# A change to a kernel

A Trainium2 kernel in raw Bass. Each change is traced through the code before it is run; then its result is given, and at the end why.

## The inputs

From the reference program:

~~~python
kernel_name = 'mk_xattn_seq_d4_seqx_r8_168a00'
~~~

The reference program's inputs, by name, type and shape:

~~~text
x: float32 [4, 256, 128]
ctx_1024: float32 [4, 256, 128]
pos_BxS2: int32 [4, 256]
L0_xattn_Wq: float32 [128, 128]
L0_xattn_bq: float32 [128]
L0_xattn_Wk: float32 [128, 128]
L0_xattn_Wv: float32 [128, 128]
L0_xattn_bv: float32 [128]
L0_xattn_Wo: float32 [128, 128]
L0_xattn_bo: float32 [128]
L1_xattn_attn_qkv_w: float32 [128, 384]
L1_xattn_attn_qkv_b: float32 [384]
L1_xattn_attn_proj_w: float32 [128, 128]
L1_xattn_attn_proj_b: float32 [128]
L1_xattn_crs_qkv_w: float32 [128, 384]
L1_xattn_crs_qkv_b: float32 [384]
L1_xattn_crs_proj_w: float32 [128, 128]
L1_xattn_crs_proj_b: float32 [128]
L1_xattn_mlp_fc1_w: float32 [128, 512]
L1_xattn_mlp_fc1_b: float32 [512]
L1_xattn_mlp_fc2_w: float32 [512, 128]
L1_xattn_mlp_fc2_b: float32 [128]
L1_xattn_ada_w: float32 [128, 1152]
L1_xattn_ada_b: float32 [1152]
L2_xattn_W_qkv: float32 [384, 128]
L2_xattn_b_qkv: float32 [384]
L2_xattn_W_o: float32 [128, 128]
L2_xattn_b_o: float32 [128]
L2_xattn_ln_gamma: float32 [128]
L2_xattn_ln_beta: float32 [128]
L3_xattn_Wq: float32 [128, 128]
L3_xattn_bq: float32 [128]
L3_xattn_Wk: float32 [128, 128]
L3_xattn_bk: float32 [128]
L3_xattn_Wv: float32 [128, 128]
L3_xattn_bv: float32 [128]
L3_xattn_Wo: float32 [128, 128]
L3_xattn_bo: float32 [128]
L3_xattn_ln_gamma: float32 [128]
L3_xattn_ln_beta: float32 [128]
~~~

## The kernel

This version passes the check below. Parts that the changes do not touch are left out, as marked.

~~~python
from contextlib import ExitStack
import numpy as np
import concourse.bass as bass
import concourse.mybir as mybir
F32 = mybir.dt.float32
BF16 = mybir.dt.bfloat16
I32 = mybir.dt.int32
ALU = mybir.AluOpType
ACT = mybir.ActivationFunctionType
AX = mybir.AxisListType
B, T, D = 4, 256, 128
H, DH = 16, 8
P = 128
NT = T // P
PAIRS = H // 2
SCALE = float(DH) ** -0.5
PHASES = 5
UNITS = PHASES * B
MAX_POS = 512
POS_CHUNKS = MAX_POS // P
PARTS = 3
SLOTS = ((0, 2), (1, 1), (2, 0), (0, 1), (1, 0), (0, 0))
# ... lines 23 to 28 stand in the diff
W_NAMES = ["q0", "q0r", "k0", "k0r", "v0", "o0",
           "q1", "k1", "v1", "o1", "q2", "k2", "v2", "o2",
           "fc1a", "fc1b", "fc1c", "fc1d", "fc2a", "fc2b", "fc2c", "fc2d",
           "ada0", "ada1", "ada2", "ada3", "ada4", "ada5", "ada6", "ada7", "ada8",
           "q3", "k3", "v3", "o3", "q4", "k4", "v4", "o4"]
W_AT = {n: i for i, n in enumerate(W_NAMES)}
W_GROUPS = (("q0", "o0"), ("q1", "fc2d"), ("ada0", "ada8"), ("q3", "o4"))
# ... lines 36 to 39 left out
R_AT = {n: i for i, n in enumerate(R_NAMES)}
# ... lines 41 to 43 left out
    return phase in (1, 2)
def n_banks(u):
    return PAIRS if halves(u // B) else 2 * PAIRS
def n_chunks(u):
    return PAIRS // 2 if halves(u // B) else PAIRS
def finish_steps(u):
    phase = u // B
    steps = ["unstack", "heads_t", "out_proj"]
    if phase < 4:
        steps.append("norm_t")
# ... lines 54 to 126 stand in the diff
    order = {}
    seen = {}
    for st in steps:
        assert st not in order, st
        order[st] = seen.get(st[0], 0)
        seen[st[0]] = order[st] + 1
    def no(*step):
        return order[step]
    with ExitStack() as ctx:
        def sb(name, shape, dt=F32):
            return ctx.enter_context(nc.sbuf_tensor(name, shape, dt))
        def sem(name):
            return ctx.enter_context(nc.semaphore(name))
# ... lines 140 to 161 left out
        q_f = sb("q_f", [P, 2, 2, T])
        rope_a = sb("rope_a", [P, T])
        rope_b = sb("rope_b", [P, T])
        split_r = sb("split_r", [P, 2, T])
        q_parts = sb("q_parts", [P, 2, PARTS, T], BF16)
        k_parts = sb("k_parts", [P, 2, PARTS, 2, T], BF16)
# ... lines 168 to 174 stand in the diff
        probs = sb("probs", [P, 4, CHUNK])
        pos_i = probs[:, 0, :].bitcast(I32)
        pos_neg = probs[:, 1, :]
# ... lines 178 to 181 left out
        heads_t = sb("heads_t", [P, T])
        base = sb("base", [P, 2, NT, D])
        base_mlp = sb("base_mlp", [P, 2, NT, D])
        gated = sb("gated", [P, NT, D])
        stats = sb("stats", [P, NT, 6])
        mean_var = sb("mean_var", [P, NT, 2])
        var_eps = sb("var_eps", [P, NT])
        minus_half = sb("minus_half", [P, NT])
        rstd = sb("rstd", [P, NT])
        normed = sb("normed", [P, NT, D])
        hidden = sb("hidden", [P, 4, T])
        ps_max = [ctx.enter_context(nc.psum_tensor(f"ps_max{i}", [P, BANK], F32)) for i in range(2)]
        ps_score = [ctx.enter_context(nc.psum_tensor(f"ps_score{i}", [P, CHUNK], F32)) for i in range(2)]
        ps_heads = ctx.enter_context(nc.psum_tensor("ps_heads", [P, BANK], F32))
        ps_small = ctx.enter_context(nc.psum_tensor("ps_small", [P, BANK], F32))
# ... lines 197 to 199 left out
        ctx_loaded = sem("ctx_loaded")
        src_loaded = sem("src_loaded")
        x_loaded = sem("x_loaded")
        rows_loaded = sem("rows_loaded")
        pos_loaded = sem("pos_loaded")
        q_placed = [sem(f"q_placed{i}") for i in range(STACK_BUFS)]
# ... lines 206 to 214 stand in the diff
        silu_exp = sem("silu_exp")
        silu_ready = sem("silu_ready")
        quant_abs = sem("quant_abs")
        quant_ready = sem("quant_ready")
        gate_bias_ready = sem("gate_bias_ready")
        small_ready = sem("small_ready")
        small_used = sem("small_used")
        max_scored = sem("max_scored")
        max_taken = sem("max_taken")
        max_split = sem("max_split")
        scored = sem("scored")
# ... lines 226 to 231 stand in the diff
        base_ready = sem("base_ready")
        base_mlp_ready = sem("base_mlp_ready")
        x_updated = sem("x_updated")
        mlp_added = sem("mlp_added")
        var_ready = sem("var_ready")
        rstd_ready = sem("rstd_ready")
        norm_ready = sem("norm_ready")
# ... lines 239 to 243 left out
        def V(name):
            return vec[:, V_AT[name]:V_AT[name] + 1]
        def row2(name):
            return rows[:, R_AT[name]:R_AT[name] + 1, :].broadcast_to([P, NT, D])
# ... lines 248 to 251 left out
        def group_of_chunk(n):
# ... lines 253 to 256 left out
            return 4 * u + (n // 2 if n_chunks(u) == 8 else n)
        def until(seq, u):
            return seq[u % STACK_BUFS], u // STACK_BUFS + 1
        def kv_source(u):
# ... lines 261 to 266 stand in the diff
            return x_updated, u - B + 1
        @block.sync
        def _(sp):
            def load_w(g):
                lo, hi = W_AT[W_GROUPS[g][0]], W_AT[W_GROUPS[g][1]] + 1
                sp.dma_start(w[:, lo:hi, :], a["w"][:, lo * D:hi * D].rearrange("p (a b) -> p a b", b=D)
                             ).then_inc(w_loaded[g], 16)
            sp.dma_start(const[:, :], a["const"]).then_inc(const_loaded, 16)
            load_w(0)
            sp.dma_start(src_t[:, :, :], a["x_t"].rearrange("b c t -> c b t")).then_inc(src_loaded, 16)
            sp.dma_start(x[:, :, :, :].rearrange("p b n c -> p (b n) c"),
                         a["x"].rearrange("b (n p) c -> p (b n) c", p=P)).then_inc(x_loaded, 16)
# ... lines 279 to 286 stand in the diff
                    buf = u % STACK_BUFS
                    if u >= STACK_BUFS:
                        sp.wait_ge(scored, chunks_until(u - STACK_BUFS))
                    sp.wait_ge(q_split if kind == "q" else k_split, u + 1)
                    for slot, (q_part, k_part) in enumerate(SLOTS):
                        r = SLOT_ROWS * slot
                        if kind == "q":
                            sp.dma_start(q_stack[r:r + SLOT_ROWS, buf, :, :], q_parts[:, u % 2, q_part, :]
                                         ).then_inc(q_placed[buf], 16)
                        else:
# ... lines 297 to 305 stand in the diff
                    sp.dma_start(q_stack[MAX_ROW:MAX_ROW + MAX_ROWS, u % STACK_BUFS, :, :], max_rows[:, u % 2, :]
                                 ).then_inc(max_placed[u % STACK_BUFS], 16)
                if st[0] == "small" and st[1] == "out_proj" and st[2] // B == PHASES - 1:
                    b = st[2] % B
                    sp.wait_ge(small_used, no(*st) + 1)
                    sp.dma_start(a["out"][b].rearrange("(n p) c -> p n c", p=P), x[:, b, :, :]
                                 ).then_inc(out_stored, 16)
            sp.wait_ge(out_stored, 16 * B)
# ... lines 314 to 357 stand in the diff
                        pool.wait_ge(k_split, u + 1)
                if st[0] == "score" and st[2] == 0:
                    u = st[1]
                    phase, b = divmod(u, B)
                    if phase == 0 and b == 0:
                        pool.wait_ge(x_loaded, 16)
                        pool.wait_ge(rows_loaded, 16)
                    if phase:
                        pool.wait_ge(*new_x(u - B))
                    if phase == 3:
                        pool.wait_ge(mlp_added, b + 1)
                    if u >= 2:
                        pool.wait_ge(*new_x(u - 2))
                    if phase in (1, 2):
                        if u == B:
                            pool.wait_ge(small_used, no("small", "gate", 2 * B - 1) + 1)
                            for g in range(3):
                                bias = rows[:, R_AT[("bo1", "bo2", "bfc2")[g]], :].unsqueeze(1).broadcast_to([P, 2 * B, D])
                                link(nc.gpsimd.tensor_tensor(gate_bias[:, g, :, :], gates[:, :, g, :], bias, ALU.mult))
                        add = gate_bias[:, phase - 1, 2 * b:2 * b + 2, :]
# ... lines 378 to 389 stand in the diff
                    pool.wait_ge(*new_x(u))
                    if b >= 2:
                        pool.wait_ge(mlp_added, b - 1)
                    nc.gpsimd.tensor_tensor(base_mlp[:, b % 2, :, :], x[:, b, :, :], gate_bias[:, 2, 2 * b:2 * b + 2, :],
                                            ALU.add).then_inc(base_mlp_ready, 1)
        @block.tensor
        def _(pe):
            def mm(out, lhs_t, rhs, start=True, stop=True, **k):
                return nc.tensor.matmul(out, lhs_t, rhs, start=start, stop=stop, **k)
            pe.wait_ge(const_loaded, 16)
            for st in steps:
                if st[0] == "max":
                    _, u, i = st
                    n = no(*st)
                    phase = u // B
# ... lines 405 to 411 stand in the diff
                        pe.wait_ge(max_taken, n - 1)
                    out = ps_max[n % 2]
                    if halves(phase):
# ... lines 415 to 426 stand in the diff
                    n = no(*st)
                    phase = u // B
                    buf = u % STACK_BUFS
# ... lines 430 to 435 stand in the diff
                    if halves(phase):
                        for hl in range(4):
                            for s in range(NT):
# ... lines 439 to 452 stand in the diff
                    phase = u // B
                    g, i = divmod(k, 2)
                    first = chunks_until(u) - n_chunks(u)
                    buf = u % STACK_BUFS
                    if k == 0:
                        pe.wait_ge(small_used, no("small", "v", u) + 1)
                        if u:
                            pe.wait_ge(heads_copied, u)
                    if halves(phase):
                        pe.wait_ge(exped, first + k + 1)
                        pr = probs[:, (first + k) % 4, :]
                        for s in range(NT):
                            for j in range(4):
                                h = 4 * k + j
                                col = (j * NT + s) * P
# ... lines 468 to 471 left out
                    else:
                        pe.wait_ge(exped, first + 2 * k + 2)
                        for kt in range(NT):
                            for j in range(4):
                                h = 4 * k + j
                                pr = probs[:, (first + 2 * k + j // 2) % 4, :]
                                col = ((j % 2) * NT + kt) * T
                                last = mm(ps_heads[32 * j:32 * j + 32, g * T:(g + 1) * T],
                                          v_cols[:, buf, kt, h, :], pr[:, col:col + T],
# ... lines 481 to 487 stand in the diff
                    if n:
                        pe.wait_ge(small_used, n)
                    out = ps_small
                    if kind == "rope":
# ... lines 492 to 504 left out
                    elif kind == "gate":
                        last = mm(out[:, 0:3 * D].rearrange("p (a b) -> p a b", a=3), silu_rep[:, u, :],
                                  w[:, W_AT["ada2"]:W_AT["ada8"] + 1:3, :])
                    elif kind == "gamma":
                        pe.wait_ge(quant_abs, 1)
                        pe.wait_ge(dve_const, 2)
                        last = mm(out[:, 0:4], mean_mat[:, :], quant_s[:, 0, :])
                    elif kind in ("q", "k"):
                        if u == 0 and kind == "q":
                            pe.wait_ge(w_loaded[0], 16)
                            pe.wait_ge(src_loaded, 16)
                        if u == 0 and kind == "k":
                            pe.wait_ge(ctx_loaded, 16)
                        if u == B and kind == "q":
                            pe.wait_ge(w_loaded[1], 16)
                        if u == 3 * B and kind == "q":
                            pe.wait_ge(w_loaded[3], 16)
                        if u == 4 * B and kind == "q":
                            pe.wait_ge(quant_ready, 1)
                        src = (src_t if kind == "q" else kv_source(u))[:, b, :]
                        last = mm(out[:, 0:T], W(f"{kind}{phase}"), src)
# ... lines 526 to 568 left out
        def _(act):
# ... lines 570 to 574 left out
            act.wait_ge(ctx_loaded, 16)
# ... lines 576 to 578 left out
            for st in steps:
                if st[0] == "score":
                    _, u, c = st
# ... lines 582 to 587 left out
                elif st[0] == "value" and st[2] == 3:
                    u = st[1]
                    act.wait_ge(valued, 4 * u + 4)
                    if u:
                        act.wait_ge(small_ready, no("small", "unstack", u - 1) + 1)
                    nc.scalar.activation(heads_raw[:, :], ps_heads[:, :], ACT.Copy).then_inc(heads_copied, 1)
                elif st[0] == "small":
                    _, kind, u = st
                    n = no(*st)
                    phase, b = divmod(u, B)
# ... lines 598 to 608 stand in the diff
                            act.wait_ge(v_cleared, u + 1)
                        else:
                            act.wait_ge(valued, 4 * (u - STACK_BUFS) + 4)
                        dst = v_cols[:, u % STACK_BUFS, :, :, :].rearrange("p n (g r) c -> p (n g) r c", g=2)
                        src = ps_small[:, 0:NT * D].rearrange("p (m r c) -> p m r c", m=2 * NT, c=DH)
# ... lines 614 to 616 left out
                        last.then_inc(small_used, 1)
                    elif kind == "heads_t":
                        act.wait_ge(small_ready, n + 1)
                        nc.scalar.activation(heads_t[:, :], ps_small[:, 0:T], ACT.Identity, bias=V(f"bv{phase}")
                                             ).then_inc(small_used, 1)
                    elif kind == "norm_t":
                        act.wait_ge(small_ready, n + 1)
                        if phase == 3:
                            nc.scalar.activation(src_t[:, b, :], ps_small[:, 0:T], ACT.Identity, bias=V("b4"),
                                                 scale=V("g4")).then_inc(small_used, 1)
                        else:
                            for s in range(NT):
                                last = nc.scalar.activation(src_t[:, b, s * P:(s + 1) * P], ps_small[:, s * P:(s + 1) * P],
                                                            ACT.Identity,
                                                            bias=mods[:, 2 * phase, 2 * b + s:2 * b + s + 1],
                                                            scale=mods[:, 2 * phase + 1, 2 * b + s:2 * b + s + 1])
                            last.then_inc(small_used, 1)
                    elif kind in ("fc1_lo", "fc1_hi"):
                        act.wait_ge(small_ready, n + 1)
# ... lines 636 to 639 left out
                        last.then_inc(small_used, 1)
                    elif kind == "x_t":
                        act.wait_ge(small_ready, n + 1)
                        nc.scalar.activation(src_t[:, b, :], ps_small[:, 0:T], ACT.Copy).then_inc(small_used, 1)
        @block.vector
        def _(dve):
            chain = [0]
            def link(ins):
                chain[0] += 1
                ins.then_inc(dve_chain, 1)
                dve.wait_ge(dve_chain, chain[0])
            def place_onehot(b):
                pf = pos_f[:, b * T:(b + 1) * T]
                for c in range(POS_CHUNKS):
# ... lines 654 to 678 stand in the diff
            link(nc.vector.tensor_tensor(rope_rest, tab, rope_parts[:, 0, :], ALU.subtract))
            link(nc.vector.tensor_copy(rope_parts[:, 1, :], rope_rest))
            nc.vector.tensor_tensor(rope_parts[:, 2, :], rope_rest, rope_parts[:, 1, :], ALU.subtract
                                    ).then_inc(rope_split, 1)
            dve.wait_ge(pos_loaded, 16)
            link(nc.vector.tensor_copy(pos_f[:, :], pos_i))
            link(nc.vector.tensor_scalar(pos_neg, pos_f[:, :], 0.0, float(MAX_POS), ALU.is_lt, ALU.mult))
            link(nc.vector.tensor_tensor(pos_f[:, :], pos_f[:, :], pos_neg, ALU.add))
# ... lines 687 to 698 stand in the diff
                dve.wait_ge(silu_exp, 1)
                link(nc.vector.tensor_scalar(silu[:, 1, :], silu[:, 0, :], 1.0, None, ALU.add))
                link(nc.vector.reciprocal(silu[:, 2, :], silu[:, 1, :]))
                link(nc.vector.tensor_tensor(silu[:, 3, :].rearrange("p (b s) -> p b s", b=B), ctx_t[:, :, 0:2],
                                             silu[:, 2, :].rearrange("p (b s) -> p b s", b=B), ALU.mult))
# ... lines 704 to 708 left out
            def quantise():
# ... lines 710 to 720 left out
                nc.vector.tensor_tensor(wt, wt, quant[:, :, :], ALU.add).then_inc(quant_ready, 1)
            for st in steps:
                if st[0] == "max":
                    _, u, i = st
# ... lines 725 to 728 left out
                    if halves(u // B):
                        src = ps_max[n % 2][:, :].rearrange("p (s a k) -> p s a k", s=NT, a=2)
                        dst = neg_max[:, u % 2, :, :, i]
                    else:
                        pair, qt = divmod(i, NT)
                        src = ps_max[n % 2][:, :].rearrange("p (a k) -> p a k", a=2)
                        dst = neg_max[:, u % 2, qt, :, pair]
                    nc.vector.tensor_reduce(dst, src, AX.X, ALU.max, negate=True).then_inc(max_taken, 1)
                    if i == n_banks(u) - 1:
                        dve.wait_ge(max_taken, n + 1)
                        if u >= 2:
                            dve.wait_ge(small_ready, no("small", "max_t", u - 2) + 1)
                        m = neg_max[:, u % 2, :, :, :].rearrange("p n a e -> p (n a) e")
# ... lines 742 to 747 stand in the diff
                    phase, b = divmod(u, B)
                    if kind in ("q", "k") and phase == 0:
                        dve.wait_ge(small_ready, n + 1)
# ... lines 751 to 758 stand in the diff
                                dve.wait_ge(rows_loaded, 32)
                            nc.vector.scalar_tensor_tensor(rope_a[:, :], ps_small[:, 0:T], V("bq0"), cos, ALU.add, ALU.mult)
                            last = nc.vector.scalar_tensor_tensor(rope_b[:, :], ps_small[:, T:2 * T], V("bq0r"), sin,
                                                                  ALU.add, ALU.mult)
# ... lines 763 to 765 left out
                        last.then_inc(small_used, 1)
                        dve.wait_ge(small_used, n + 1)
                        nc.vector.tensor_tensor(q_f[:, u % 2, 0 if kind == "q" else 1, :], rope_a[:, :], rope_b[:, :],
                                                ALU.add).then_inc(roped, 1)
# ... lines 770 to 773 left out
                    elif kind == "mod":
                        dve.wait_ge(small_ready, n + 1)
# ... lines 776 to 778 left out
                        last.then_inc(small_used, 1)
                    elif kind == "gate":
                        dve.wait_ge(small_ready, n + 1)
                        nc.vector.tensor_tensor(gates[:, u, :, :], ps_small[:, 0:3 * D].rearrange("p (a b) -> p a b", a=3),
                                                rows[:, R_AT["gate1"]:R_AT["gate3"] + 1, :], ALU.add).then_inc(small_used, 1)
                    elif kind == "gamma":
                        dve.wait_ge(small_ready, n + 1)
                        nc.vector.tensor_copy(quant_s[:, 1, :], ps_small[:, 0:4]).then_inc(small_used, 1)
                        dve.wait_ge(small_used, n + 1)
                        quantise()
                    elif kind == "max_t":
                        dve.wait_ge(small_ready, n + 1)
                        if u >= 2:
                            s_, n_ = until(max_placed, u - 2)
                            dve.wait_ge(s_, 16 * n_)
                        nc.vector.tensor_copy(max_rows[:, u % 2, :], ps_small16[0:32, 0:T]).then_inc(small_used, 1)
                    elif kind == "unstack":
                        dve.wait_ge(small_ready, n + 1)
                        src = ps_small[:, :].rearrange("p (m e) -> p m e", e=2 * DH)
                        link(nc.vector.reciprocal(inv_sum[:, :], src[:, :, DH]))
                        nc.vector.tensor_tensor(heads[:, :, :].rearrange("p n (h e) -> p (n h) e", e=DH), src[:, :, 0:DH],
                                                inv_sum[:, :].unsqueeze(2).broadcast_to([P, 2 * H, DH]), ALU.mult
                                                ).then_inc(small_used, 1)
                    elif kind == "out_proj":
                        dve.wait_ge(small_ready, n + 1)
# ... lines 804 to 806 left out
                        xb = x[:, b, :, :]
                        if phase in (1, 2):
                            nc.vector.tensor_tensor(gated[:, :, :], ps, gates[:, 2 * b:2 * b + 2, phase - 1, :], ALU.mult
                                                    ).then_inc(small_used, 1)
                            dve.wait_ge(small_used, n + 1)
# ... lines 812 to 830 stand in the diff
                        dve.wait_ge(small_ready, n + 1)
                        dve.wait_ge(base_mlp_ready, b + 1)
                        ps = ps_small[:, 0:NT * D].rearrange("p (n c) -> p n c", n=NT)
                        nc.vector.tensor_tensor(gated[:, :, :], ps, gates[:, 2 * b:2 * b + 2, 2, :], ALU.mult
                                                ).then_inc(small_used, 1)
                        dve.wait_ge(small_used, n + 1)
                        nc.vector.tensor_tensor(x[:, b, :, :], gated[:, :, :], base_mlp[:, b % 2, :, :], ALU.add
                                                ).then_inc(mlp_added, 1)
def host_layout(inp):
    i = {k: np.asarray(v) for k, v in inp.items()}
    par, d, pair = np.meshgrid(np.arange(2), np.arange(DH), np.arange(PAIRS), indexing="ij")
# ... lines 842 to 845 left out
    def col(wt, k):
# ... lines 847 to 850 left out
    for p, n in ((1, "attn"), (2, "crs")):
        qkv, bias = i[f"L1_xattn_{n}_qkv_w"], i[f"L1_xattn_{n}_qkv_b"].reshape(3, D)
# ... lines 853 to 862 left out
    qkv, bias = i["L2_xattn_W_qkv"].T, i["L2_xattn_b_qkv"].reshape(3, D)
# ... lines 864 to 903 left out
~~~

## The check

Each version is built for the chip and then run in the instruction-level simulator with its race detector on. The run must end, and the outputs must be finite and agree with the reference within bounds. A version can fail by a data race, a semaphore race, a deadlock, NaN or inf, wrong values, a read of memory that it has not written, or a refusal by the build. The simulator fills memory that was never written with NaN and refuses most reads of bytes that still belong to an earlier tile. The race detector takes semaphore waits and drains, with what follows from them, as order. Queue order serves between TensorE's matmuls and transposes, except in the row-tile case below; on another engine it does not order a compute instruction's write after an earlier compute instruction's read, whatever the distance. It also counts as data races, when nothing orders them, two engines on one PSUM bank and 32-partition quadrant, reads included; two matmuls from different row tiles of one tiling mode into one bank and quadrant; and two Pool instructions in which different Q7 cores both read or both write the same 16 partitions, the cores being counted from each operand's start partition. A wait on an engine's compute instruction covers its earlier compute instructions. Most reads of SBUF or PSUM bytes last written under another tensor's name are refused, padding included.

## Change 1, to the kernel above

~~~diff
--- before.py
+++ after.py
@@ -23,6 +23,7 @@
 SLOT_ROWS = 2 * DH
 MAX_ROW = SLOT_ROWS * len(SLOTS)
 MAX_ROWS = 4
+SCORE_ROWS = MAX_ROW + MAX_ROWS
 STACK_BUFS = 3
 BANK = 512
 CHUNK = 2 * BANK
@@ -54,73 +55,99 @@
     if phase == 2:
         steps += ["fc1_lo", "fc1_hi", "fc2", "x_t"]
     return steps
+def slot_steps(u):
+    short = u < UNITS and n_chunks(u) < PAIRS
+    mlp = u >= 2 and (u - 2) // B == 2
+    at = []
+    def put(kind, v, when):
+        if 0 <= v < UNITS:
+            at.append((when, kind, v))
+    if mlp and short:
+        names = [("fc1_lo", u - 2), ("fc1_hi", u - 2), ("unstack", u - 1), ("fc2", u - 2), ("heads_t", u - 1), ("x_t", u - 2),
+                 ("out_proj", u - 1), ("q", u + 2), ("k", u + 2), ("max_t", u + 1), ("v", u + 2), ("norm_t", u - 1)]
+        times = [.02, .10, .18, .26, .34, .42, .50, .56, .64, .74, .84, .92]
+    elif mlp:
+        names = [("fc1_lo", u - 2), ("fc1_hi", u - 2), ("unstack", u - 1), ("fc2", u - 2), ("heads_t", u - 1), ("x_t", u - 2),
+                 ("q", u + 2), ("out_proj", u - 1), ("k", u + 2), ("v", u + 2), ("norm_t", u - 1), ("max_t", u + 1)]
+        times = [.02, .06, .12, .16, .22, .27, .32, .37, .42, .50, .60, .80]
+    elif short:
+        names = [("q", u + 2), ("k", u + 2), ("unstack", u - 1), ("v", u + 2), ("heads_t", u - 1), ("out_proj", u - 1),
+                 ("max_t", u + 1), ("norm_t", u - 1)]
+        times = [.00, .08, .18, .28, .36, .48, .66, .80]
+    else:
+        names = [("q", u + 2), ("k", u + 2), ("unstack", u - 1), ("heads_t", u - 1), ("v", u + 2), ("out_proj", u - 1),
+                 ("norm_t", u - 1), ("max_t", u + 1)]
+        times = [.00, .06, .12, .20, .26, .32, .60, .80]
+    mlp_before = {"fc1_lo", "fc1_hi", "fc2", "x_t"}
+    for (kind, v), when in zip(names, times):
+        if kind in mlp_before or 0 <= v < UNITS:
+            if kind == "norm_t" and v // B == 4:
+                continue
+            put(kind, v, when)
+            if kind == "out_proj" and v // B < 4:
+                gap = .06 if not short else .10
+                put("norm", v, when + gap)
+                if v // B == 3:
+                    put("norm2", v, when + 2.5 * gap)
+    if u < 2:
+        at.append((-.01, "rope", u + 2))
+    setup = [("mod", 0)] + [("gate", i) for i in range(2 * B)] + [("gamma", 0)]
+    if u < B:
+        at += [(.44 + .12 * k, *setup[3 * u + k]) for k in range(3) if 3 * u + k < len(setup)]
+    return sorted(at)
 def make_schedule():
     s = []
-    def small(*steps):
-        for kind, u in steps:
-            if 0 <= u < UNITS or kind in ("mod", "gate", "gamma", "rope"):
-                s.append(("small", kind, u))
-    def banks(u, lo, hi):
-        if u < UNITS:
-            n = n_banks(u)
-            s.extend(("max", u, i) for i in range(int(lo * n), int(hi * n)))
-    small(("rope", 0), ("q", 0), ("k", 0), ("v", 0), ("rope", 1), ("q", 1), ("k", 1), ("v", 1))
-    banks(0, 0, 1)
-    small(("max_t", 0))
-    banks(1, 0, .25)
-    setup = [("mod", 0)] + [("gate", i) for i in range(2 * B)] + [("gamma", 0)]
-    for u in range(UNITS + 1):
-        n = n_chunks(u) if u < UNITS else 4
-        at = {}
-        fin = [(k, u - 1) for k in finish_steps(u - 1)] if u >= 1 else []
-        prep = [("q", u + 2), ("k", u + 2), ("v", u + 2)] if u + 2 < UNITS else []
-        late = []
-        if u >= 2 and (u - 2) // B == 2:
-            late = [(k, u - 2) for k in finish_steps(u - 2)[4:]]
+    def small(kind, u):
+        s.append({"norm": ("norm", u, 0), "norm2": ("norm", u, 1)}.get(kind, ("small", kind, u)))
+    for u in range(2):
+        for kind in ("rope", "k", "q", "v"):
+            small(kind, u)
+        if u == 0:
+            s.extend(("max", 0, i) for i in range(n_banks(0)))
+            small("max_t", 0)
+    lead = 0
+    for u in range(UNITS + 2):
+        if u >= UNITS:
+            for _, kind, v in slot_steps(u):
+                small(kind, v)
             if u == UNITS:
-                late = []
-        if u >= 1 and (u - 1) // B == 2:
-            fin = fin[:4]
-        if u == 0:
-            prep = [("rope", 2)] + prep
-        if u == 1:
-            prep = [("rope", 3)] + prep
-        if n == 8:
-            if late:
-                order = {0: late[:2], 1: late[2:3] + fin[:1], 2: late[3:], 3: fin[1:2] + prep[:1],
-                         4: prep[1:2] + fin[2:3], 5: prep[2:], 6: fin[3:]}
+                s.insert(len(s) - sum(1 for _ in slot_steps(u)), ("value", u - 1, 3))
+            continue
+        n = n_chunks(u)
+        main = []
+        nb = n_banks(u + 1) if u + 1 < UNITS else 0
+        left = [("max", u + 1, i) for i in range(lead, nb)]
+        lead = 0
+        ahead = []
+        if u + 2 < UNITS:
+            lead = n_banks(u + 2) // 4 if (u < 2 * B - 2 or u >= 3 * B) else 0
+            ahead = [("max", u + 2, i) for i in range(lead)]
+        body = n * .75
+        for c in range(n):
+            main.append(("score", u, c))
+            if c == 0 and u >= 1:
+                main.append(("value", u - 1, 3))
+            elif n == 8 and c >= 2 and c % 2 == 0:
+                main.append(("value", u, c // 2 - 1))
+            elif n == 4 and c >= 1:
+                main.append(("value", u, c - 1))
+            if c < body:
+                k = -(-len(left) // max(1, int(body) - c))
+                main += left[:k]
+                left = left[k:]
             else:
-                order = {0: prep[:-1], 1: prep[-1:] + fin[:1], 2: fin[1:2], 3: fin[2:3], 5: fin[3:4]}
-            at[6] = [("max_t", u + 1)] + order.pop(6, [])
-            at.update(order)
-        else:
-            if late:
-                at = {0: late[:2] + fin[:1], 1: late[2:] + fin[1:2], 2: prep + fin[2:3],
-                      3: [("max_t", u + 1)] + fin[3:]}
-            else:
-                at = {0: prep[:2] + fin[:1], 1: prep[2:] + fin[1:2], 2: fin[2:3] + [("max_t", u + 1)], 3: fin[3:]}
-        if u < B and setup:
-            for c in range(1, 8):
-                if setup and c % 2 == 0:
-                    at.setdefault(c, [])
-                    at[c] = at[c] + [setup.pop(0)]
-        for c in range(n):
-            if u < UNITS:
-                s.append(("score", u, c))
-            if c < n - 2:
-                banks(u + 1, .25 + .75 * c / (n - 2), .25 + .75 * (c + .5) / (n - 2))
-            if c == 0 and u >= 1:
-                s.append(("value", u - 1, 3))
-            elif u < UNITS and c >= 1:
-                if n == 8 and c % 2 == 0:
-                    s.append(("value", u, c // 2 - 1))
-                if n == 4:
-                    s.append(("value", u, c - 1))
-            small(*at.get(c, []))
-            if c < n - 2:
-                banks(u + 1, .25 + .75 * (c + .5) / (n - 2), .25 + .75 * (c + 1) / (n - 2))
-            else:
-                banks(u + 2, (c - n + 2) * .125, (c - n + 3) * .125)
+                k = -(-len(ahead) // (n - c))
+                main += ahead[:k]
+                ahead = ahead[k:]
+        smalls = slot_steps(u)
+        for i, st in enumerate(main):
+            s.append(st)
+            while smalls and smalls[0][0] <= (i + 1) / len(main) and (i > 0 or smalls[0][0] < 0.05):
+                small(*smalls.pop(0)[1:])
+                if smalls and smalls[0][0] > -.005:
+                    break
+        for x in smalls:
+            small(*x[1:])
     return s
 def build(nc, a):
     steps = make_schedule()
@@ -168,7 +195,6 @@
         q_stack = sb("q_stack", [P, STACK_BUFS, PAIRS, T], BF16)
         k_stack = sb("k_stack", [P, STACK_BUFS, H, T], BF16)
         v_cols = sb("v_cols", [P, STACK_BUFS, NT, H, 32])
-        zero_rows = sb("zero_rows", [MAX_ROWS, PAIRS * T], BF16)
         neg_max = sb("neg_max", [P, 2, NT, 2, PAIRS])
         max_parts = sb("max_parts", [P, 2, NT, 2, 2, PAIRS], BF16)
         max_rows = sb("max_rows", [32, 2, T], BF16)
@@ -206,9 +232,9 @@
         k_placed = [sem(f"k_placed{i}") for i in range(STACK_BUFS)]
         max_placed = [sem(f"max_placed{i}") for i in range(STACK_BUFS)]
         out_stored = sem("out_stored")
-        cleared = sem("cleared")
+        k_cleared = sem("k_cleared")
         v_cleared = sem("v_cleared")
-        stack_cleared = sem("stack_cleared")
+        ones_set = sem("ones_set")
         dve_const = sem("dve_const")
         rope_split = sem("rope_split")
         onehot_ready = sem("onehot_ready")
@@ -226,6 +252,7 @@
         exped = sem("exped")
         valued = sem("valued")
         heads_copied = sem("heads_copied")
+        first_part = sem("first_part")
         roped = sem("roped")
         q_split = sem("q_split")
         k_split = sem("k_split")
@@ -261,6 +288,14 @@
             return src_t if halves(u // B) else ctx_t
         def keys_tile(phase, s):
             return s if phase == 1 else 1 - s
+        def part_views(kind, u):
+            if kind == "q":
+                return [(slice(0, P), [q_parts[:, u % 2, j, :] for j in range(PARTS)])]
+            return [(slice(64 * par, 64 * par + 64), [k_parts[64 * par:64 * par + 64, u % 2, j, par, :] for j in range(PARTS)])
+                    for par in range(2)]
+        def turn(kind, u):
+            other = "k" if kind == "q" else "q"
+            return 1 if no("small", kind, u) < no("small", other, u) else 2
         def new_x(u):
             if u // B in (0, 4):
                 return small_used, no("small", "out_proj", u) + 1
@@ -279,8 +314,6 @@
             load_w(2)
             load_w(1)
             load_w(3)
-            sp.wait_ge(cleared, 2)
-            sp.wait_ge(stack_cleared, STACK_BUFS)
             for st in steps:
                 if st[0] == "small" and st[1] in ("q", "k"):
                     _, kind, u = st
@@ -297,9 +330,6 @@
                             sp.dma_start(k_stack[r:r + SLOT_ROWS, buf, :, :].rearrange("p h t -> p (h t)"),
                                          k_parts[:, u % 2, k_part, :, :].rearrange("p a t -> p (a t)")
                                          ).then_inc(k_placed[buf], 16)
-                    if kind == "q":
-                        sp.dma_start(q_stack[MAX_ROW:MAX_ROW + MAX_ROWS, buf, :, :].rearrange("p e t -> p (e t)"),
-                                     zero_rows[:, :]).then_inc(q_placed[buf], 16)
                 if st[0] == "small" and st[1] == "max_t":
                     u = st[2]
                     sp.wait_ge(small_used, no(*st) + 1)
@@ -314,44 +344,49 @@
         @block.gpsimd
         def _(pool):
             chain = [0]
-            norms = 0
             def link(ins):
                 chain[0] += 1
                 ins.then_inc(pool_chain, 1)
                 pool.wait_ge(pool_chain, chain[0])
             link(nc.gpsimd.memset(minus_half[:, :], -0.5))
-            nc.gpsimd.memset(zero_rows[:, :], 0.0).then_inc(cleared, 1)
-            nc.gpsimd.memset(k_parts[:, :, :, :, :].rearrange("p b j a t -> p (b j a t)"), 0.0).then_inc(cleared, 1)
-            pool.wait_ge(cleared, 2)
-            for buf in range(STACK_BUFS):
-                flat = v_cols[:, buf, :, :, :].rearrange("p n h c -> p (n h c)")
-                link(nc.gpsimd.memset(flat, 0.0))
+            for par in range(2):
+                rows_ = slice(64 * (1 - par), 64 * (1 - par) + 64)
+                link(nc.gpsimd.memset(k_parts[rows_, :, :, par, :].rearrange("p b j t -> p (b j) t"), 0.0))
+            nc.gpsimd.memset(minus_half[:, :], -0.5).then_inc(k_cleared, 1)
+            pool.wait_ge(k_cleared, 1)
+            def set_buffers(buf):
+                r = slice(MAX_ROW, MAX_ROW + MAX_ROWS)
+                r_even = slice(MAX_ROW, MAX_ROW + MAX_ROWS // 2)
+                link(nc.gpsimd.memset(k_stack[r, buf, 1::2, :], 1.0))
+                link(nc.gpsimd.memset(k_stack[r_even, buf, 1::2, :].bitcast(F32), 0.0))
+                link(nc.gpsimd.memset(k_stack[r, buf, 0::2, :].bitcast(F32), 0.0))
+                nc.gpsimd.memset(k_stack[r_even, buf, 0::2, :], 1.0).then_inc(ones_set, 1)
+                pool.wait_ge(ones_set, buf + 1)
+                link(nc.gpsimd.memset(v_cols[:, buf, :, :, :].rearrange("p n h c -> p (n h c)"), 0.0))
                 for i in range(2):
                     v = v_cols[:, buf, :, :, :].rearrange("p n (g r) c -> p (n g) r c", g=2)[:, :, 4 * i:4 * i + 4, 16 * i + 8:16 * i + 16]
                     last = nc.gpsimd.memset(v, 1.0)
                 last.then_inc(v_cleared, 1)
+                pool.wait_ge(v_cleared, buf + 1)
             for st in steps:
                 if st[0] == "small" and st[1] in ("q", "k"):
                     _, kind, u = st
+                    if kind == "k" and u < STACK_BUFS:
+                        set_buffers(u)
                     which = 0 if kind == "q" else 1
                     if u // B:
                         pool.wait_ge(small_used, no(*st) + 1)
                     else:
-                        pool.wait_ge(roped, 2 * u + which + 1)
+                        pool.wait_ge(first_part, 2 * u + turn(kind, u))
                     if u >= 2:
                         s_, n_ = until(q_placed if kind == "q" else k_placed, u - 2)
-                        pool.wait_ge(s_, 16 * (len(SLOTS) + (kind == "q")) * n_)
-                    full = q_f[:, u % 2, which, :]
-                    for par in ((None,) if kind == "q" else (0, 1)):
-                        half = slice(0, P) if par is None else slice(par * 64, par * 64 + 64)
-                        part = [q_parts[:, u % 2, j, :] if par is None else k_parts[half, u % 2, j, par, :]
-                                for j in range(PARTS)]
-                        rest = split_r[half, which, :]
-                        link(nc.gpsimd.tensor_copy(part[0], full[half, :]))
-                        link(nc.gpsimd.tensor_tensor(rest, full[half, :], part[0], ALU.subtract))
-                        link(nc.gpsimd.tensor_copy(part[1], rest))
+                        pool.wait_ge(s_, 16 * len(SLOTS) * n_)
+                    for half, part in part_views(kind, u):
+                        full, rest = q_f[half, u % 2, which, :], split_r[half, which, :]
+                        link(nc.gpsimd.tensor_tensor(rest, full, part[0], ALU.subtract))
+                        link(nc.gpsimd.tensor_tensor(part[1], full, part[0], ALU.subtract))
                         last = nc.gpsimd.tensor_tensor(part[2], rest, part[1], ALU.subtract)
-                        if par == 0:
+                        if kind == "k" and half.start == 0:
                             link(last)
                     last.then_inc(q_split if kind == "q" else k_split, 1)
                     if kind == "k":
@@ -378,12 +413,9 @@
                     else:
                         add = row2({0: "bo0", 3: "bo3", 4: "bo4"}[phase])
                     nc.gpsimd.tensor_tensor(base[:, u % 2, :, :], x[:, b, :, :], add, ALU.add).then_inc(base_ready, 1)
-                if st[0] == "small" and st[1] == "out_proj" and st[2] // B < 4:
-                    for _ in range(2 if st[2] // B == 3 else 1):
-                        pool.wait_ge(var_ready, norms + 1)
-                        nc.gpsimd.tensor_tensor(rstd[:, :], var_eps[:, :], minus_half[:, :], ALU.pow
-                                                ).then_inc(rstd_ready, 1)
-                        norms += 1
+                if st[0] == "norm":
+                    pool.wait_ge(var_ready, no(*st) + 1)
+                    nc.gpsimd.tensor_tensor(rstd[:, :], var_eps[:, :], minus_half[:, :], ALU.pow).then_inc(rstd_ready, 1)
                 if st[0] == "small" and st[1] == "norm_t" and st[2] // B == 2:
                     u = st[2]
                     b = u % B
@@ -405,7 +437,7 @@
                     buf = u % STACK_BUFS
                     if i == 0:
                         s_, n_ = until(q_placed, u)
-                        pe.wait_ge(s_, 16 * (len(SLOTS) + 1) * n_)
+                        pe.wait_ge(s_, 16 * len(SLOTS) * n_)
                         s_, n_ = until(k_placed, u)
                         pe.wait_ge(s_, 16 * len(SLOTS) * n_)
                     if n >= 2:
@@ -415,12 +447,12 @@
                         for s in range(NT):
                             kt = keys_tile(phase, s)
                             last = mm(out[:, s * 2 * P:(s + 1) * 2 * P].rearrange("p (a b) -> p a b", a=2),
-                                      q_stack[:, buf, i, s * P:(s + 1) * P],
-                                      k_stack[:, buf, 2 * i:2 * i + 2, kt * P:(kt + 1) * P])
+                                      q_stack[0:MAX_ROW, buf, i, s * P:(s + 1) * P],
+                                      k_stack[0:MAX_ROW, buf, 2 * i:2 * i + 2, kt * P:(kt + 1) * P])
                     else:
                         pair, qt = divmod(i, NT)
-                        last = mm(out[:, :], q_stack[:, buf, pair, qt * P:(qt + 1) * P],
-                                  k_stack[:, buf, 2 * pair:2 * pair + 2, :].rearrange("p a b -> p (a b)"))
+                        last = mm(out[:, :], q_stack[0:MAX_ROW, buf, pair, qt * P:(qt + 1) * P],
+                                  k_stack[0:MAX_ROW, buf, 2 * pair:2 * pair + 2, :].rearrange("p a b -> p (a b)"))
                     last.then_inc(max_scored, 1)
                 elif st[0] == "score":
                     _, u, c = st
@@ -430,6 +462,8 @@
                     if c == 0:
                         s_, n_ = until(max_placed, u)
                         pe.wait_ge(s_, 16 * n_)
+                        if u < STACK_BUFS:
+                            pe.wait_ge(ones_set, u + 1)
                     if n >= 2:
                         pe.wait_ge(exped, n - 1)
                     out = ps_score[n % 2]
@@ -439,14 +473,14 @@
                                 h = 4 * c + hl
                                 kt = keys_tile(phase, s)
                                 col = (hl * NT + s) * P
-                                last = mm(out[:, col:col + P], k_stack[:, buf, h, kt * P:(kt + 1) * P],
-                                          q_stack[:, buf, h // 2, s * P:(s + 1) * P])
+                                last = mm(out[:, col:col + P], k_stack[0:SCORE_ROWS, buf, h, kt * P:(kt + 1) * P],
+                                          q_stack[0:SCORE_ROWS, buf, h // 2, s * P:(s + 1) * P])
                     else:
                         for hl in range(2):
                             for kt in range(NT):
                                 col = (hl * NT + kt) * T
-                                last = mm(out[:, col:col + T], k_stack[:, buf, 2 * c + hl, kt * P:(kt + 1) * P],
-                                          q_stack[:, buf, c, :])
+                                last = mm(out[:, col:col + T], k_stack[0:SCORE_ROWS, buf, 2 * c + hl, kt * P:(kt + 1) * P],
+                                          q_stack[0:SCORE_ROWS, buf, c, :])
                     last.then_inc(scored, 1)
                 elif st[0] == "value":
                     _, u, k = st
@@ -481,7 +515,7 @@
                                           start=(i == 0 and kt == 0), stop=(i == 1 and kt == 1),
                                           skip_group_check=True, tile_position=(0, 32 * j))
                     last.then_inc(valued, 1)
-                else:
+                elif st[0] == "small":
                     _, kind, u = st
                     n = no(*st)
                     phase, b = divmod(u, B)
@@ -598,11 +632,26 @@
                     if kind == "rope":
                         act.wait_ge(small_ready, n + 1)
                         nc.scalar.activation(rope_cs[:, u, :], ps_small[:, :], ACT.Copy).then_inc(small_used, 1)
-                    elif kind in ("q", "k") and phase:
-                        act.wait_ge(small_ready, n + 1)
-                        act.wait_ge(q_split if kind == "q" else k_split, u - 1)
-                        nc.scalar.activation(q_f[:, u % 2, 0 if kind == "q" else 1, :], ps_small[:, 0:T], ACT.Identity,
-                                             bias=V(f"b{kind}{phase}")).then_inc(small_used, 1)
+                    elif kind in ("q", "k"):
+                        if u >= 2:
+                            act.wait_ge(q_split if kind == "q" else k_split, u - 1)
+                            s_, n_ = until(q_placed if kind == "q" else k_placed, u - 2)
+                            act.wait_ge(s_, 16 * len(SLOTS) * n_)
+                        if kind == "k" and u == 0:
+                            act.wait_ge(k_cleared, 1)
+                        f = q_f[:, u % 2, 0 if kind == "q" else 1, :]
+                        if phase:
+                            act.wait_ge(small_ready, n + 1)
+                            nc.scalar.activation(f, ps_small[:, 0:T], ACT.Identity, bias=V(f"b{kind}{phase}"))
+                            for half, part in part_views(kind, u):
+                                last = nc.scalar.activation(part[0], ps_small[half, 0:T], ACT.Identity,
+                                                            bias=V(f"b{kind}{phase}")[half, :])
+                            last.then_inc(small_used, 1)
+                        else:
+                            act.wait_ge(roped, 2 * u + turn(kind, u))
+                            for half, part in part_views(kind, u):
+                                last = nc.scalar.activation(part[0], f[half, :], ACT.Copy)
+                            last.then_inc(first_part, 1)
                     elif kind == "v":
                         act.wait_ge(small_ready, n + 1)
                         if u < STACK_BUFS:
@@ -654,25 +703,19 @@
                     last = nc.vector.tensor_scalar(onehot[:, b % 2, c, :], pf, const[:, C_IOTA + c:C_IOTA + c + 1],
                                                    None, ALU.is_equal)
                 last.then_inc(onehot_ready, 1)
-            norms = [0]
-            def layer_norm(src, eps, out, done):
+            def norm_stats(src, eps):
                 for qt in range(NT):
                     last = nc.vector.bn_stats(stats[:, qt, :], src[:, qt, :])
                 link(last)
                 for qt in range(NT):
                     last = nc.vector.bn_aggr(mean_var[:, qt, :], stats[:, qt, :])
                 link(last)
-                k = norms[0]
-                norms[0] += 1
                 nc.vector.tensor_scalar(var_eps[:, :], mean_var[:, :, 1], eps, None, ALU.add).then_inc(var_ready, 1)
-                dve.wait_ge(rstd_ready, k + 1)
+            def norm_apply(src):
                 for qt in range(NT):
-                    last = nc.vector.tensor_scalar(out[:, qt, :], src[:, qt, :], mean_var[:, qt, 0:1],
+                    last = nc.vector.tensor_scalar(normed[:, qt, :], src[:, qt, :], mean_var[:, qt, 0:1],
                                                    rstd[:, qt:qt + 1], ALU.subtract, ALU.mult)
-                if done is None:
-                    link(last)
-                else:
-                    last.then_inc(done, 1)
+                return last
             dve.wait_ge(const_loaded, 16)
             tab = const[:, C_ROPE:C_COLS]
             link(nc.vector.tensor_copy(rope_parts[:, 0, :], tab))
@@ -687,12 +730,6 @@
             link(nc.vector.tensor_scalar(pos_f[:, :], pos_f[:, :], 0.0, float(MAX_POS - 1), ALU.max, ALU.min))
             place_onehot(0)
             place_onehot(1)
-            for buf in range(STACK_BUFS):
-                nc.vector.memset(q_stack[:, buf, :, :].rearrange("p a b -> p (a b)").bitcast(F32), 0.0)
-                link(nc.vector.memset(k_stack[:, buf, :, :].rearrange("p a b -> p (a b)").bitcast(F32), 0.0))
-                link(nc.vector.memset(k_stack[MAX_ROW:MAX_ROW + MAX_ROWS, buf, 1::2, :], 1.0))
-                nc.vector.memset(k_stack[MAX_ROW:MAX_ROW + MAX_ROWS // 2, buf, 0::2, :], 1.0)
-                nc.vector.memset(k_stack[MAX_ROW:MAX_ROW + MAX_ROWS // 2, buf, 1::2, :], 0.0).then_inc(stack_cleared, 1)
             nc.vector.tensor_copy(ident16[:, :], ident).then_inc(dve_const, 1)
             nc.vector.memset(mean_mat[:, :], 1.0 / (D * D)).then_inc(dve_const, 1)
             def setup_rest():
@@ -742,6 +779,20 @@
                         mp = max_parts[:, u % 2, :, :, :, :].rearrange("p n a j e -> p (n a) j e")
                         link(nc.vector.tensor_copy(mp[:, :, 0, :], m))
                         nc.vector.tensor_tensor(mp[:, :, 1, :], m, mp[:, :, 0, :], ALU.subtract).then_inc(max_split, 1)
+                elif st[0] == "norm":
+                    _, u, which = st
+                    phase, b = divmod(u, B)
+                    dve.wait_ge(rstd_ready, no(*st) + 1)
+                    if u:
+                        dve.wait_ge(small_ready, no("small", "norm_t", u - 1) + 1)
+                    if phase == 3 and which == 0:
+                        link(norm_apply(gated[:, :, :]))
+                        link(nc.vector.tensor_tensor(gated[:, :, :], normed[:, :, :], row2("g3"), ALU.mult))
+                        nc.vector.tensor_tensor(x[:, b, :, :], gated[:, :, :], row2("b3"), ALU.add).then_inc(x_updated, 1)
+                        dve.wait_ge(*new_x(u))
+                        norm_stats(x[:, b, :, :], 1e-5)
+                    else:
+                        norm_apply(gated[:, :, :] if phase == 1 else x[:, b, :, :]).then_inc(norm_ready, 1)
                 elif st[0] == "small":
                     _, kind, u = st
                     n = no(*st)
@@ -751,8 +802,8 @@
                         dve.wait_ge(small_used, no("small", "rope", u) + 1)
                         if u >= 2:
                             dve.wait_ge(q_split if kind == "q" else k_split, u - 1)
-                        if 2 * u + (kind == "k"):
-                            dve.wait_ge(roped, 2 * u + (kind == "k"))
+                        if 2 * u + turn(kind, u) > 1:
+                            dve.wait_ge(roped, 2 * u + turn(kind, u) - 1)
                         cos, sin = rope_cs[:, u, 0:T], rope_cs[:, u, T:2 * T]
                         if kind == "q":
                             if u == 0:
@@ -812,19 +863,15 @@
                             to = gated[:, :, :] if phase == 1 else xb
                             nc.vector.tensor_tensor(to, gated[:, :, :], bs, ALU.add).then_inc(x_updated, 1)
                             dve.wait_ge(*new_x(u))
-                            layer_norm(to, 1e-6, normed, norm_ready)
+                            norm_stats(to, 1e-6)
                         elif phase == 0:
                             nc.vector.tensor_tensor(xb, ps, bs, ALU.add).then_inc(small_used, 1)
                             dve.wait_ge(small_used, n + 1)
-                            layer_norm(xb, 1e-6, normed, norm_ready)
+                            norm_stats(xb, 1e-6)
                         elif phase == 3:
                             nc.vector.tensor_tensor(gated[:, :, :], ps, bs, ALU.add).then_inc(small_used, 1)
                             dve.wait_ge(small_used, n + 1)
-                            layer_norm(gated[:, :, :], 1e-5, normed, None)
-                            link(nc.vector.tensor_tensor(gated[:, :, :], normed[:, :, :], row2("g3"), ALU.mult))
-                            nc.vector.tensor_tensor(xb, gated[:, :, :], row2("b3"), ALU.add).then_inc(x_updated, 1)
-                            dve.wait_ge(*new_x(u))
-                            layer_norm(xb, 1e-5, normed, norm_ready)
+                            norm_stats(gated[:, :, :], 1e-5)
                         else:
                             nc.vector.tensor_tensor(x[:, b, :, :], ps, bs, ALU.add).then_inc(small_used, 1)
                     elif kind == "fc2":
~~~

### Trace

1. The hunks in order.
- Constants: `SCORE_ROWS` = 96 + 4 = 100.
- Schedule: `slot_steps` and a new `make_schedule`. Small steps are placed by fraction of the slot, the start-up order becomes rope, k, q, v, and "norm" is a step kind of its own.
- Memory and semaphores: `zero_rows` goes. `k_cleared`, `ones_set` and `first_part` come.
- Helpers: `part_views` and `turn`.
- SP: the clear waits and the zero DMA go.
- Pool: clears move into `set_buffers`, parts 1 and 2 are rewritten, and rstd is computed at "norm".
- PE: max uses rows 0:96 and score rows 0:100. The placed count is 6 × 16.
- ACT: writes part 0 of q and k.
- DVE: the layer norm is split into stats and apply, the stack memsets go, and the rope waits use `turn`.

2. Row contraction. `MAX_ROW` = 16 × 6 = 96. The six DMAs of 16 rows write rows 0 to 95 of both stacks, so max reads only written bytes. Score reads rows 96 to 99. Those rows of `q_stack` come from the max DMA, under `max_placed`. Those of `k_stack` come from the Pool memsets, under `ones_set` u+1 for u < 3, and they persist afterwards. Is the pattern right? Odd heads get 1 in all four rows, then 0 in 96 and 97. Even heads get 0 in all four, then 1 in 96 and 97. Each memset is linked or waited on. Start partition 96 is legal. The replaced pattern is reproduced.

3. Parts. Pool clears the off-parity halves of `k_parts` and raises `k_cleared`. ACT writes `part[0]` only in the matching parity, and its own waits before u ≥ 2 cover `q_split`/`k_split` u-1 and the placed DMAs of u-2. Does Pool read `part[0]` too early? In phase 0 it waits `first_part` ≥ 2u + turn. For k(0) turn is 1, for q(0) it is 2, which matches the increments. In later phases `small_used` comes after the last ACT write. `rest - part[1]` is linked behind both writers. This closes on `pool.wait_ge(first_part, ...)`.

4. Norms. `var_ready` rises once per stats call and Pool waits `no(*st) + 1`. For unit 12, norm 0 runs stats again before norm 1, so the counts stay aligned. `normed` is guarded by `small_ready` of norm_t(u-1). `mean_var` is rewritten only after a linked `bn_stats`, whose wait covers the earlier apply. `gated` is not touched by fc2 between out_proj and norm: in slot 13 fc2(11) is at .16 and out_proj(12) at .37. This is ordered.

5. Start-up order. The new loop is `for kind in ("rope", "k", "q", "v")`, so the first projection on PE is k(0). The PE code is unchanged: `if u == 0 and kind == "q": pe.wait_ge(w_loaded[0], 16)` and `if u == 0 and kind == "k": pe.wait_ge(ctx_loaded, 16)`. The k(0) matmul takes `W("k0")` from `w`, which the SP DMA `load_w(0)` writes. Before it PE has waited `const_loaded`, the rope step's waits, `small_used` ≥ 1 and `ctx_loaded`. Could one of these carry `w_loaded[0]`?
- `small_used` 1 comes from ACT's rope copy, behind `ctx_loaded` and PE's rope matmul.
- The rope matmul's producers are `rope_parts` and `onehot`, from DVE behind `const_loaded` and `pos_loaded`.
- None of the printed waits concerns w group 0.
- Could completion of another load imply this one? The Trainium skill's DMA page says completion is not FIFO per issuing engine, and only the full count shows that its data landed.
The waits inside the left-out rope lines and ACT's opening lines are not visible, but the rope product does not use w. The write of `w[:, q0..o0]` and the PE read are therefore unordered. The formerly first q(0) supplied that order.

6. The same reordering on DVE: `dve.wait_ge(rows_loaded, 32)` sits under `kind == "q"` and `u == 0`. The k operands are on left-out lines 763 to 765, so nothing is decided there. At later weight groups q(4), q(12) and q(16) still precede their k, so the waits on groups 1 and 3 stand.

7. Middle of the schedule: does max_t(u+1) always follow every max of u+1? In slot 0, `left` holds 16 banks spread 3,3,3,3,2,2. The last is item 24 of 31, fraction .774, below .80, which holds. Slot 3 has its last at 15 of 20, .75, which holds too.

8. Slot 4 is short: n = 4, body = 3, unit 5 has 8 banks with lead 2, so `left` is 6, two per chunk. Main has four items per chunk and 16 in all, with the last max(5, 7) at index 11. Smalls pop as follows:
- i=0 q, i=1 k, i=2 unstack (.1875), i=4 v, i=5 heads_t, i=7 out_proj, i=9 norm (.625).
- i=10 pops max_t, since 11/16 = .6875 ≥ .66.
So max_t(5) precedes max(5, 7) in every engine's stream. DVE then waits for `small_ready` of max_t before reducing bank 7. `max_split` for unit 5 is raised only after bank 7. PE's wait for it is on a left-out line. If it is there, PE holds before the matmul that DVE needs, and the run stalls in slot 4.

9. Tail: slot 20 has three smalls for unit 19, and value(19, 3) is inserted before them. Slot 21 is empty. The setup list of ten entries is consumed at 3u+k = 0..9. Both counts close.

10. Weighing. Two faults are found. The missing order between the group 0 weight DMA and the k(0) matmul lies on the first projection of the run, and no printed wait closes it on any schedule. The inverted max_t(5) and max(5, 7) would stall the run much later, after four units. The forecast is a data race on `w`, with the hang as the second candidate.

Verdict before the run: it fails with a data race (chance of passing: 4 in 100).

### Result

The version failed with a data race.

~~~text
RaceCondition: Single-core race (core 0)
READ(w) without proper synchronization with prior op WRITE(w) that updates w_loaded0 to 16, but this READ only waited on w_loaded0 >= 0. The prior op is SDMA packets on HWDGE queue of SP (qSPDynamicHW) engines 0,1,2,3,4,5,6,7,8,9,10,11,12,13,14,15 (#1 on engine 0).
Prior Instruction I-53 :  SP DMACopy out=[dt.float32@w_set:[[4992, 128], [1, 768]]] in=[dt.float32@in_w_set:[[4992, 128], [1, 768]]] queue=qSPDynamicHW mode=Copy oob_is_err=True cce_op=AluOpType.bypass single_packet=False ant_dge_precooked=True  update:S[w_loaded0]+=16
Current Instruction I-1035 :  PE Matmult wait:S[ctx_loaded]>=16 out=[dt.float32@ps_small_set:[[512, 128], [1, 256]]] in=[dt.float32@ctx_t_set:[[1024, 128], [1, 256]], dt.float32@w_set+256:[[4992, 128], [1, 128]]] start_tensor_calc=True stop_tensor_calc=True tile_size=(128, 128) tile_position=(0, 0) 
~~~

## Trying a fix

Step 5: I-1035, k(0), reads `w` knowing `w_loaded0` >= 0; I-53 gives 16. Wait for k(0). Step 6's `rows_loaded` has this slip. Step 8's inversion needs a hold. Pool's unwaited q(0) and q(2) tails precede `set_buffers` writes from partition 96 by other Q7 cores.

~~~diff
--- before.py
+++ after.py
@@ -143,5 +143,6 @@
         for i, st in enumerate(main):
             s.append(st)
-            while smalls and smalls[0][0] <= (i + 1) / len(main) and (i > 0 or smalls[0][0] < 0.05):
+            while (smalls and smalls[0][0] <= (i + 1) / len(main) and (i > 0 or smalls[0][0] < 0.05)
+                   and (smalls[0][1] != "max_t" or ("max", u + 1, nb - 1) not in main[i + 1:])):
                 small(*smalls.pop(0)[1:])
                 if smalls and smalls[0][0] > -.005:
@@ -390,4 +391,5 @@
                             link(last)
                     last.then_inc(q_split if kind == "q" else k_split, 1)
+                    pool.wait_ge(q_split if kind == "q" else k_split, u + 1)
                     if kind == "k":
                         pool.wait_ge(k_split, u + 1)
@@ -549,4 +551,5 @@
                             pe.wait_ge(src_loaded, 16)
                         if u == 0 and kind == "k":
+                            pe.wait_ge(w_loaded[0], 16)
                             pe.wait_ge(ctx_loaded, 16)
                         if u == B and kind == "q":
@@ -806,7 +809,7 @@
                             dve.wait_ge(roped, 2 * u + turn(kind, u) - 1)
                         cos, sin = rope_cs[:, u, 0:T], rope_cs[:, u, T:2 * T]
+                        if u == 0:
+                            dve.wait_ge(rows_loaded, 32)
                         if kind == "q":
-                            if u == 0:
-                                dve.wait_ge(rows_loaded, 32)
                             nc.vector.scalar_tensor_tensor(rope_a[:, :], ps_small[:, 0:T], V("bq0"), cos, ALU.add, ALU.mult)
                             last = nc.vector.scalar_tensor_tensor(rope_b[:, :], ps_small[:, T:2 * T], V("bq0r"), sin,
~~~

The first projection now waits for the full 16 of its weight DMA, and DVE waits for both row loads before either kind. The hold keeps max_t behind the last bank in slots 4 to 11 and in slot 18, and the steps behind it keep their order. The Pool wait is on its own earlier instruction, so it cannot stall. The risk is a hidden race or a dependency on a left-out line that the new schedule or the `first_part` hand-over breaks. Chance of passing: 66 in 100.

The patched version passed the check.

The pass confirms that the patched version is free of the reported race; it was not run on a chip. The patch cures that fault and keeps the change. The hold and the Pool wait were not tested alone. Pool now pauses after every q, although `set_buffers` needs this only for k(1) and k(2). The "slip" at `rows_loaded` is a guess: k's operands on DVE are left out, so that wait may be surplus.

## Why change 1 failed

The rule that decides: a reader needs its own engine's wait on the semaphore of the DMA that fills the buffer, or another order that follows from semaphore waits and drains. Before the change q(0) came first on PE, and its wait also covered k(0).

The message asks for this wait. The Trainium skill's DMA page agrees: completion is not FIFO per issuing engine, and only the full count shows that the data landed. A chip could thus multiply by weights not yet landed. How often it would is not run.

The trace in hindsight. Step 5 decided it, and holds. Step 8's inversion is in the printed lines: max_t(5) pops at index 10, ahead of max(5, 7) at index 11. Slot 18 has it too, at index 19 against 20. The stall rests on a left-out PE wait and is not run; the patched version holds max_t back.

Steps 2 and 3 left one pair open. Pool's last q(0) subtract covers all 128 partitions, and nothing waits for it before `set_buffers(1)` writes from partition 96; q(2) and `set_buffers(2)` are alike. Cores are counted from the start partition, so core 6 and core 0 write the same partitions. Before the change the clears preceded all the splits.

Step 3 also passed over `split_r`: q(1)'s last subtract reads it and q(2) rewrites it. The schedule ordered them: max(1, 0) precedes q(2) on PE and waits for `q_placed` of unit 1, whose DMAs follow `q_split` 2, and Pool's q(2) waits for `first_part`. The patched version's `q_split` wait orders both pairs directly. No run showed either as a fault.

To carry over. When a schedule edit swaps the first two users of a loaded buffer, find the wait that sat under the old first user and check whether the new first user still passes it. Check one-engine scratch buffers such as `split_r` for the same reason, and Pool instructions that newly become neighbours with different start partitions.
